# Prefetching the residual input tiles two units ahead on the sync queue

A Trainium2 kernel in raw Bass, reviewed for correctness before it was run.

## The reference

~~~python
import numpy as np
import jax
import jax.numpy as jnp
def _softmax(x, axis=-1):
    return jax.nn.softmax(x, axis=axis)
def _gelu(x):
    return jax.nn.gelu(x, approximate=True)
def _silu(x):
    return jax.nn.silu(x)
def _sigmoid(x):
    return jax.nn.sigmoid(x)
def _layernorm(x, axis=-1, eps=1e-05):
    m = jnp.mean(x, axis=axis, keepdims=True)
    v = jnp.var(x, axis=axis, keepdims=True)
    return (x - m) / jnp.sqrt(v + eps)
def _scatter_add(tgt, idx, src, axis=0):
    return tgt.at[idx].add(src)
def _segment_sum(src, seg, n):
    return jax.ops.segment_sum(src, seg, n)
kernel_name = 'mk_xattn_ffn_d1_seqx_r8_9e6e47'
def setup_inputs(seed: int=0):
    np.random.seed(seed)
    _w = jnp.asarray
    def _rec_inputs():
        import jax
        import jax.numpy as jnp
        _rk = jax.random.key(seed)
        x = -0.0002928 + 1 * jax.random.normal(jax.random.fold_in(_rk, 1), (16, 128, 256), jnp.float32)
        _lenS = 128 - jax.random.randint(jax.random.fold_in(_rk, 7), (16,), 0, max(1, 128 // 4) + 1, jnp.int32)
        _lenS2 = 128 - jax.random.randint(jax.random.fold_in(_rk, 8), (16,), 0, max(1, 128 // 4) + 1, jnp.int32)
        fside_S2_0 = -0.00337071 + 1.01897 * jax.random.normal(jax.random.fold_in(_rk, 11), (128,), jnp.float32)
        _ctx_2048P = jax.random.normal(jax.random.fold_in(_rk, 12), (16, 16, 256), jnp.float32)
        _ctx_2048c = jax.random.dirichlet(jax.random.fold_in(_rk, 512), 0.3 * jnp.ones((16,), jnp.float32), (16, 128))
        _ctx_2048t = jnp.einsum('bsk,bkd->bsd', _ctx_2048c, _ctx_2048P)
        _ctx_2048t = _ctx_2048t * jax.lax.rsqrt(jnp.mean(jnp.square(_ctx_2048t)) + 1e-12) * 0.953939
        ctx_2048 = 0.000675642 + 1.00031 * (_ctx_2048t + 0.3 * jax.random.normal(jax.random.fold_in(_rk, 612), (16, 128, 256), jnp.float32))
        return (x, fside_S2_0, ctx_2048)
    x, fside_S2_0, ctx_2048 = _rec_inputs()
    def _L0_xattn_setup():
        import jax, jax.numpy as jnp
        import numpy as np
        key = jax.random.key(seed)
        ks = jax.random.split(key, 5)
        B, D, L, NH = (2, 128, 256, 8)
        H = D // NH
        return {'v': jax.random.normal(ks[0], (B, D, L), jnp.float32), 'k': jax.random.normal(ks[1], (H, L), jnp.float32) * 0.1, 'bias': jax.random.normal(ks[2], (D,), jnp.float32), 'x1': jax.random.normal(ks[3], (B, D, L), jnp.float32), 'x2': jax.random.normal(ks[4], (B, D, L), jnp.float32), 'num_heads': NH}
    _L0_xattn_all = _L0_xattn_setup()
    _L0_xattn_in = {k: v for k, v in _L0_xattn_all.items() if k in ('k',)}
    del _L0_xattn_all
    def _L0_ffn_setup():
        import jax, jax.numpy as jnp
        import numpy as np
        DIM = 256
        INTER = 176
        E = 16
        TOPK = 4
        G = 4
        TOPK_G = 2
        N_SHARED = 2
        SHARED_INTER = N_SHARED * INTER
        ROUTE_SCALE = 1.0
        def _moe_forward(x, Wg, W1, W3, W2, Ws1, Ws3, Ws2):
            B, S, D = x.shape
            xt = x.reshape(-1, D)
            T = xt.shape[0]
            scores = jax.nn.softmax(xt @ Wg.T, axis=-1)
            sg = scores.reshape(T, G, E // G)
            group_scores = sg.max(axis=-1)
            gidx = jax.lax.top_k(group_scores, TOPK_G)[1]
            gmask = jax.nn.one_hot(gidx, G, dtype=jnp.float32).sum(axis=1) > 0
            masked = jnp.where(gmask[:, :, None], sg, -jnp.inf).reshape(T, E)
            topi = jax.lax.top_k(masked, TOPK)[1]
            weights = jnp.take_along_axis(scores, topi, axis=1) * ROUTE_SCALE
            combine = jnp.zeros((T, E), xt.dtype).at[jnp.arange(T)[:, None], topi].add(weights)
            h = jax.nn.silu(jnp.einsum('td,eid->eti', xt, W1)) * jnp.einsum('td,eid->eti', xt, W3)
            expert_out = jnp.einsum('eti,edi->etd', h, W2)
            y = jnp.einsum('etd,te->td', expert_out, combine)
            z = jax.nn.silu(xt @ Ws1.T) * (xt @ Ws3.T) @ Ws2.T
            return (y + z).reshape(B, S, D)
        key = jax.random.key(seed)
        ks = jax.random.split(key, 8)
        s = 0.02
        x = jax.random.normal(ks[0], (1, 256, DIM), dtype=jnp.float32)
        Wg = jax.random.normal(ks[1], (E, DIM), dtype=jnp.float32) * s
        W1 = jax.random.normal(ks[2], (E, INTER, DIM), dtype=jnp.float32) * s
        W3 = jax.random.normal(ks[3], (E, INTER, DIM), dtype=jnp.float32) * s
        W2 = jax.random.normal(ks[4], (E, DIM, INTER), dtype=jnp.float32) * s
        Ws1 = jax.random.normal(ks[5], (SHARED_INTER, DIM), dtype=jnp.float32) * s
        Ws3 = jax.random.normal(ks[6], (SHARED_INTER, DIM), dtype=jnp.float32) * s
        Ws2 = jax.random.normal(ks[7], (DIM, SHARED_INTER), dtype=jnp.float32) * s
        return {'x': x, 'Wg': Wg, 'W1': W1, 'W3': W3, 'W2': W2, 'Ws1': Ws1, 'Ws3': Ws3, 'Ws2': Ws2}
    _L0_ffn_all = _L0_ffn_setup()
    _L0_ffn_in = {k: v for k, v in _L0_ffn_all.items() if k in ('Wg', 'W1', 'W3', 'W2', 'Ws1', 'Ws3', 'Ws2')}
    del _L0_ffn_all
    return {'x': x, 'fside_S2_0': fside_S2_0, 'ctx_2048': ctx_2048, 'L0_xattn_k': _L0_xattn_in['k'], 'L0_ffn_Wg': _L0_ffn_in['Wg'], 'L0_ffn_W1': _L0_ffn_in['W1'], 'L0_ffn_W3': _L0_ffn_in['W3'], 'L0_ffn_W2': _L0_ffn_in['W2'], 'L0_ffn_Ws1': _L0_ffn_in['Ws1'], 'L0_ffn_Ws3': _L0_ffn_in['Ws3'], 'L0_ffn_Ws2': _L0_ffn_in['Ws2']}
def reference(x, fside_S2_0, ctx_2048, L0_xattn_k, L0_ffn_Wg, L0_ffn_W1, L0_ffn_W3, L0_ffn_W2, L0_ffn_Ws1, L0_ffn_Ws3, L0_ffn_Ws2):
    import jax
    import jax.numpy as jnp
    def _L0_xattn_ref(v, k, bias, x1, x2, num_heads):
        import jax, jax.numpy as jnp
        import numpy as np
        B, D, L = v.shape
        H = D // num_heads
        fft_size = 2 * L
        vr = v.reshape(B, H, num_heads, L)
        x1r = x1.reshape(B, H, num_heads, L)
        x2r = x2.reshape(B, H, num_heads, L)
        kv = vr[:, :, :, None, :] * x2r[:, :, None, :, :]
        k_f = jnp.fft.rfft(k.astype(jnp.float32), n=fft_size)
        y = jnp.fft.irfft(jnp.fft.rfft(kv, n=fft_size) * k_f[None, :, None, None, :], n=fft_size)[..., :L]
        skip = bias.astype(jnp.float32).reshape(H, num_heads)[None, :, :, None, None]
        y = y + kv * skip
        out = jnp.einsum('bhijl,bhil->bhjl', y, x1r)
        return out.reshape(B, D, L)
    def _L0_ffn_ref(x, Wg, W1, W3, W2, Ws1, Ws3, Ws2):
        import jax, jax.numpy as jnp
        import numpy as np
        DIM = 256
        INTER = 176
        E = 16
        TOPK = 4
        G = 4
        TOPK_G = 2
        N_SHARED = 2
        SHARED_INTER = N_SHARED * INTER
        ROUTE_SCALE = 1.0
        def _moe_forward(x, Wg, W1, W3, W2, Ws1, Ws3, Ws2):
            B, S, D = x.shape
            xt = x.reshape(-1, D)
            T = xt.shape[0]
            scores = jax.nn.softmax(xt @ Wg.T, axis=-1)
            sg = scores.reshape(T, G, E // G)
            group_scores = sg.max(axis=-1)
            gidx = jax.lax.top_k(group_scores, TOPK_G)[1]
            gmask = jax.nn.one_hot(gidx, G, dtype=jnp.float32).sum(axis=1) > 0
            masked = jnp.where(gmask[:, :, None], sg, -jnp.inf).reshape(T, E)
            topi = jax.lax.top_k(masked, TOPK)[1]
            weights = jnp.take_along_axis(scores, topi, axis=1) * ROUTE_SCALE
            combine = jnp.zeros((T, E), xt.dtype).at[jnp.arange(T)[:, None], topi].add(weights)
            h = jax.nn.silu(jnp.einsum('td,eid->eti', xt, W1)) * jnp.einsum('td,eid->eti', xt, W3)
            expert_out = jnp.einsum('eti,edi->etd', h, W2)
            y = jnp.einsum('etd,te->td', expert_out, combine)
            z = jax.nn.silu(xt @ Ws1.T) * (xt @ Ws3.T) @ Ws2.T
            return (y + z).reshape(B, S, D)
        return _moe_forward(x, Wg, W1, W3, W2, Ws1, Ws3, Ws2)
    x = x + _L0_xattn_ref(_layernorm(x, axis=-1), L0_xattn_k, fside_S2_0, ctx_2048, ctx_2048, 8)
    x = x + _L0_ffn_ref(_layernorm(x, axis=-1), L0_ffn_Wg, L0_ffn_W1, L0_ffn_W3, L0_ffn_W2, L0_ffn_Ws1, L0_ffn_Ws3, L0_ffn_Ws2)
    return x
_drawn_inputs = setup_inputs
def setup_inputs(seed=0):
    import zlib
    import numpy as np
    out = dict(_drawn_inputs(seed))
    spreads = {}
    factors = {'L0_ffn_Wg': 8.0,
     'L0_ffn_W1': 8.0,
     'L0_ffn_W3': 8.0,
     'L0_ffn_W2': 8.0,
     'L0_ffn_Ws1': 8.0,
     'L0_ffn_Ws3': 8.0,
     'L0_ffn_Ws2': 8.0}
    for name, (base, spread) in spreads.items():
        noise = np.random.default_rng([zlib.crc32(name.encode()), seed]).standard_normal(out[name].shape)
        drawn = base * np.exp(spread * noise) if base else spread * noise
        out[name] = jnp.asarray(drawn.astype(out[name].dtype))
    for name, factor in factors.items():
        out[name] = (out[name] * factor).astype(out[name].dtype)
    return out
~~~

## The kernel before

This version passed the check below.

Parts that the change does not touch are left out, as marked.

~~~python
from contextlib import ExitStack
import numpy as np
import concourse.bass as bass
from concourse import mybir
ALU = mybir.AluOpType
ACT = mybir.ActivationFunctionType
AX_X = mybir.AxisListType.X
F32 = mybir.dt.float32
BF16 = mybir.dt.bfloat16
I32 = mybir.dt.int32
U32 = mybir.dt.uint32
P = 128
B, D, L = 16, 128, 256
H, C = 16, 8
HH = H // 2
UNITS = B * D // P
LB = L // P
KV = HH * P
EPS = 1e-5
E, TOPK, G = 16, 4, 4
GE = E // G
TOP_G = 2
INTER = 176
HI = INTER // 2
NSH = 2
TOK = B * D
REGION = TOK + P
TILES = TOK * TOPK // P + E
ROW = L + 2 * E
SW = NSH * INTER
CHUNKS = tuple((c, min(P, SW - c)) for c in range(0, SW, P))
GT = 4
GROUPS = UNITS // GT
BATCHES = 2
TB = UNITS // BATCHES
ROUTE0 = TB + 2
KEEP_WARM = 16
SCATTER0 = ROUTE0 + 5
LATE = 4
FIN = 8
DEPTH = 4
HEADS = (0, 4, 1, 5)
def build(nc, x_d, ctx_d, ctxt_d, ctxr_d, k_d, bias_d, wg_d, w13_d, w2_d, ws13_d, ws2_d, out_d):
    kpad_d = nc.dram_tensor("kpad_scratch", (H, 3 * P), F32, kind="Internal").ap()
    rows_d = nc.dram_tensor("rows_scratch", ((E + 1) * REGION, ROW), F32, kind="Internal").ap()
    y_d = nc.dram_tensor("y_scratch", (TOPK * TOK + 2 * E * P, L), F32, kind="Internal").ap()
    with ExitStack() as ctx:
        def sb(name, shape, dt=F32):
            return ctx.enter_context(nc.sbuf_tensor(name, shape, dt))
        def sem(name):
            return ctx.enter_context(nc.semaphore(name))
        bank = [ctx.enter_context(nc.psum_tensor(f"bank{i}", [P, 512], F32)) for i in range(8)]
        w13 = sb("w13", [P, E, LB, 2 * INTER])
        ws13 = sb("ws13", [P, LB, 2, SW])
        ws2 = sb("ws2", [P, len(CHUNKS), L])
        w2 = sb("w2", [HI, E, 2, L])
        wg = sb("wg", [P, LB, E])
        toep = sb("toep", [P, H, L])
        ctx_rep = sb("ctx_rep", [P, 2, HH, L])
        kv = sb("kv", [P, 2, LB, KV])
        prod = sb("prod", [P, 4, 2, L])
        ctx_n = sb("ctx_n", [P, 2, L])
        ctx_tr = sb("ctx_tr", [P, 2, LB, P])
        v = sb("v", [P, 2, L])
        vc = sb("vc", [P, 2, L])
        xn = sb("xn", [P, 2, L])
        xn_tr = sb("xn_tr", [P, 2, LB, P])
        resid = sb("resid", [P, UNITS, L])
        rows = sb("rows", [P, UNITS, ROW])
        xn_tr_all = sb("xn_tr_all", [P, UNITS, LB, P])
        logits = sb("logits", [P, UNITS, E])
        st1 = sb("st1", [P, 2, 16])
        st2 = sb("st2", [P, 2, 16])
        neg_half = sb("neg_half", [P, 1])
        ident = sb("ident", [P, P])
        sum_i = sb("sum_i", [P, 2, 32])
        blocks = sb("blocks", [P, P])
        skip_w = sb("skip_w", [P, 2, P])
        bias_c = sb("bias_c", [P, 2])
        before = sb("before", [P, P], BF16)
        ones = sb("ones", [P, P], BF16)
        low = sb("low", [P, G, G])
        io_e = sb("io_e", [P, E])
        io_tok = sb("io_tok", [P, UNITS])
        io_reg = sb("io_reg", [P, E])
        io_j = sb("io_j", [1, E])
        io_t = sb("io_t", [1, TILES])
        pad_row = sb("pad_row", [P, 2, ROW])
        top8 = sb("top8", [P, UNITS, 8])
        top_i = sb("top_i", [P, UNITS, 8], U32)
        sel_bf = sb("sel_bf", [P, UNITS, E], BF16)
        slot_i = sb("slot_i", [P, UNITS, TOPK], I32)
        tile_e = sb("tile_e", [1, TILES], I32)
        tile_row = sb("tile_row", [1, TILES + DEPTH], I32)
        pad_at = sb("pad_at", [1, E], I32)
        skip = vc
        zeros = prod[0:H, :, :, :].rearrange("p g h l -> p (g h l)")[:, 0:P - 1]
        kv_flat = kv[:].rearrange("p q b n -> p (q b n)")
        late = w13[:, E - LATE:E, :, :].rearrange("p e b n -> p (e b n)")
        tmp = [late, ctx_rep[:].rearrange("p q h l -> p (q h l)")]
        wide_m = kv_flat[0:1, 2048:2048 + TILES * E].rearrange("p (t e) -> p t e", e=E)
        meta = kv_flat[0:1, 2048 + TILES * E:2048 + TILES * (E + 6)].rearrange("p (i t) -> p i t", i=6)
        tf = toep[:].rearrange("p h l -> p (h l)")
        cut = [0]
        def carve(n):
            cut[0] += n
            return tf[:, cut[0] - n:cut[0]]
        xg = [carve(ROW) for _ in range(DEPTH)]
        x_tr = [carve(L).rearrange("p (b n) -> p b n", b=LB) for _ in range(2)]
        act1 = [carve(INTER) for _ in range(2)]
        hid = [carve(INTER) for _ in range(2)]
        hid_tr = [carve(2 * P)[0:HI, :].rearrange("p (b n) -> p b n", b=2) for _ in range(2)]
        y_sb = [carve(L) for _ in range(DEPTH)]
        gate_c = [carve(2) for _ in range(DEPTH)]
        act_s = [kv_flat[:, 3 * GT * P:4 * GT * P], prod[:, 0, :, :].rearrange("p h l -> p (h l)")]
        hid_s = [mem.rearrange("p (c n) -> p c n", c=len(CHUNKS))
                 for mem in (tmp[1][:, 2560:2560 + 3 * GT * P], kv_flat[:, 0:3 * GT * P])]
        dest_i = [sb(f"dest_i{i}", [P, 1], I32) for i in range(DEPTH)]
        fin = [mem[:, TOPK * L * i:TOPK * L * (i + 1)].rearrange("p (k l) -> p k l", k=TOPK)
               for mem in (ctx_rep[:].rearrange("p q h l -> p (q h l)"),
                           xn_tr_all[:].rearrange("p u b n -> p (u b n)")) for i in range(FIN // 2)]
        fin_a, fin_b, fin_o = ([kv_flat[:, (3 * i + n) * L:(3 * i + n + 1) * L] for i in range(DEPTH)]
                               for n in range(3))
        y_ps = [bank[i][:, :].rearrange("p (h l) -> p h l", h=2) for i in range(4)]
        o_ps = bank[4][:, 0:L]
        g_ps = bank[5][:, 0:L]
        tr_ps = bank[6][:, 0:L].rearrange("p (b n) -> p b n", b=LB)
        xn_ps = bank[7][:, 0:L].rearrange("p (b n) -> p b n", b=LB)
        logit_ps = bank[7][:, 0:E]
        rank_ps = [bank[i][:, at:at + TB * E].rearrange("p (t e) -> p t e", e=E) for i, at in ((5, 256), (6, 0))]
        count_ps = bank[6][:, 256:256 + UNITS * E].rearrange("p (t e) -> p t e", e=E)
        up_ps = [bank[i][:, 0:2 * INTER] for i in (0, 1)]
        ht_ps = [bank[i][0:HI, 0:2 * P].rearrange("p (b n) -> p b n", b=2) for i in (2, 3)]
        dn_ps = [bank[i][:, 0:L] for i in (4, 5)]
        xt_ps = [bank[i][:, 0:L].rearrange("p (b n) -> p b n", b=LB) for i in (6, 7)]
        wait_taken = sem("wait_taken")
        k_in, k_zero, toep_in = sem("k_in"), sem("k_zero"), [sem(f"toep_in{n}") for n in range(4)]
        bias_in, wg_in, wsh_in, w_in = sem("bias_in"), sem("wg_in"), sem("wsh_in"), sem("w_in")
        x0_in, x_in = sem("x0_in"), [sem("x_in0"), sem("x_in1")]
        ctr_in, cn_in, cr_in = ([sem(f"{n}{q}") for q in range(2)] for n in ("ctx_tr_in", "ctx_n_in", "ctx_rep_in"))
        const = sem("const")
        skipw_ready, sums_ready = sem("skipw_ready"), sem("sums_ready")
        s1a, s1b, s1c, s1d = sem("bn1"), sem("mean1"), sem("vareps1"), sem("rstd1")
        v_ready, vc_ready, vt_ps = sem("v_ready"), sem("vc_ready"), sem("vt_ps")
        kv0_ready, kv1_ready = sem("kv0_ready"), sem("kv1_ready")
        conv_done, prod_ready, even_done, sum_done = sem("conv_done"), sem("prod_ready"), sem("even_done"), sem("sum_done")
        g_done, skip_ready, xa_ready, resid_ready = sem("g_done"), sem("skip_ready"), sem("xa_ready"), sem("resid_ready")
        s2a, s2b, s2c, s2d, s2e = sem("bn2"), sem("mean2"), sem("vareps2"), sem("rstd2"), sem("shift2")
        xn_ready, row_ready, xt_done, xnt_ready, xnt_all = (
            sem("xn_ready"), sem("row_ready"), sem("xt_done"), sem("xnt_ready"), sem("xnt_all"))
        logits_done, logits_ready = sem("logits_done"), sem("logits_ready")
        r = sem("route_step")
        counted, pad_ready = sem("counted"), sem("pad_ready")
        mx_sub, exp_done, sel_ready, rank_done, slots_ready, map_ready = (
            sem("mx_sub"), sem("exp_done"), sem("sel_ready"), sem("rank_done"), sem("slots_ready"), sem("map_ready"))
        scattered, padded = sem("scattered"), sem("padded")
        s_up, s_silu, s_hid, s_down = sem("shared_up"), sem("shared_silu"), sem("shared_hid"), sem("shared_down")
        rows_in = [sem(f"rows_in{b}") for b in range(DEPTH)]
        xtr_ps, xtr_ready, up_done, silu_done, hid_ready, ht_done, htr_ready, dn_done = (
            sem("xtr_ps"), sem("xtr_ready"), sem("up_done"), sem("silu_done"), sem("hid_ready"), sem("ht_done"),
            sem("htr_ready"), sem("dn_done"))
        gate_ready, dest_ready, z_added, y_ready = sem("gate_ready"), sem("dest_ready"), sem("z_added"), sem("y_ready")
        tail_in = [sem(f"tail_in{b}") for b in range(DEPTH)]
        y_sent = [sem(f"y_sent{b}") for b in range(DEPTH)]
        fin_in = [sem(f"fin_in{b}") for b in range(FIN)]
        fa, fb, fc, fo = sem("fin_a"), sem("fin_b"), sem("fin_c"), sem("fin_o")
        out_sent = [sem(f"out_sent{b}") for b in range(DEPTH)]
        block = ctx.enter_context(nc.Block())
        def v_forward(q):
            part = v[:, q, :]
            return bass.AP(part.tensor, part.offset + P - 1, [list(part.ap[0]), [P, LB], [-1, P]])
        def at_least(eng, s, n):
            if isinstance(n, int) and n <= 0:
                return
            eng.wait_ge(s, n)
        def part(eng):
            eng.sem_inc(wait_taken, 1)
        def units(eng, step, between):
            for u in range(4):
                step(u, u % 2, u // 2 + 1 + u % 2, u == 0, False)
            with eng.Fori(2, ROUTE0 // 2) as it:
                step(it * 2, 0, it + 1, False, False)
                step(it * 2 + 1, 1, it + 2, False, False)
            for u in range(ROUTE0, UNITS):
                between(u)
                step(u, u % 2, u // 2 + 1 + u % 2, False, u == UNITS - 1)
            between(UNITS)
        def routed(eng, step):
            for t in range(2 * DEPTH):
                step(t, t % DEPTH, t // DEPTH)
            with eng.Fori(2, TILES // DEPTH - 1) as it:
                for b in range(DEPTH):
                    step(it * DEPTH + b, b, it)
            for b in range(DEPTH):
                step(TILES - DEPTH + b, b, TILES // DEPTH - 1)
        def tail_tile(t):
            return isinstance(t, int) and t > TILES - DEPTH
        C_IDENT, C_SUM, C_BLOCKS, C_ALL = 3, 4, 7, 18
        @block.sync
        def _(sp):
            def load(u, q, what=None):
                late = not (isinstance(u, int) and u < 2)
                if late:
                    sp.dma_start(resid[:, bass.ds(u, 1), :].rearrange("p a l -> p (a l)"),
                                 x_d[bass.ds(u, 1)].rearrange("a p l -> (a p) l")).then_inc(x_in[q], 16)
                    sp.wait_ge(kv0_ready, u - 1)
                    sp.wait_ge(kv1_ready, u - 1)
                if what in ("tr", None):
                    sp.dma_start(ctx_tr[:, q, :, :].rearrange("p b n -> p (b n)"),
                                 ctxt_d[bass.ds(u, 1)].rearrange("a p n -> (a p) n")).then_inc(ctr_in[q], 16)
                if late:
                    sp.wait_ge(skip_ready, u - 1)
                    sp.wait_ge(vc_ready, u - 1)
                if what in ("n", None):
                    sp.dma_start(ctx_n[:, q, :],
                                 ctx_d[bass.ds(u, 1)].rearrange("a p l -> (a p) l")).then_inc(cn_in[q], 16)
                if late:
                    sp.wait_ge(prod_ready, (u - 1) * 4)
                src = ctxr_d[bass.ds(u, 1)].rearrange("a g n -> (a g) n")
                src = src.unsqueeze(1).to_broadcast([2 * C, C, HH * L])
                if what in ("rep", None):
                    sp.dma_start(ctx_rep[:, q, :, :].rearrange("p h l -> p (h l)"), src).then_inc(cr_in[q], 16)
            def load_expert(e, landed):
                sp.dma_start(w13[:, bass.ds(e, 1), :, :].rearrange("p a b n -> p (a b n)"),
                             w13_d[:, bass.ds(e, 1), :, :].rearrange("p a b n -> p (a b n)")).then_inc(landed, 16)
                sp.dma_start(w2[:, bass.ds(e, 1), :, :].rearrange("p a b n -> p (a b n)"),
                             w2_d[:, bass.ds(e, 1), :, :].rearrange("p a b n -> p (a b n)")).then_inc(landed, 16)
            sp.dma_start(resid[:, 0:2, :], x_d[0:2].rearrange("u p l -> p u l")).then_inc(x0_in, 16)
            sp.dma_start(kpad_d[:, P - 1:P - 1 + L], k_d).then_inc(k_in, 16)
            sp.wait_ge(k_zero, 1)
            sp.dma_start(kpad_d[:, 0:P - 1], zeros).then_inc(k_in, 16)
            load(0, 0, "tr")
            load(0, 0, "n")
            sp.wait_ge(k_in, 32)
            def load_toep(q):
                for part in range(2):
                    h = q * HH + part * HH // 2
                    first = kpad_d[h:h + HH // 2, 0:L]
                    window = bass.AP(first.tensor, first.offset, [[1, P], [3 * P, HH // 2], [1, L]])
                    sp.dma_start(toep[:, h:h + HH // 2, :], window).then_inc(toep_in[2 * q + part], 16)
            load_toep(0)
            load(0, 0, "rep")
            sp.dma_start(bias_c[:], bias_d).then_inc(bias_in, 16)
            load(1, 1, "tr")
            load(1, 1, "n")
            load_toep(1)
            load(1, 1, "rep")
            sp.dma_start(wg[:], wg_d).then_inc(wg_in, 16)
            with sp.Fori(1, (E - LATE) // 2) as it:
                load(it * 2, 0)
                load_expert(it * 2, w_in)
                load(it * 2 + 1, 1)
                load_expert(it * 2 + 1, w_in)
            for u in range(E - LATE, UNITS):
                load(u, u % 2)
                if u == E - LATE:
                    sp.dma_start(ws13[:], ws13_d).then_inc(wsh_in, 16)
                elif u == E - LATE + 1:
                    sp.dma_start(ws2[:, 0:2, :], ws2_d[0:2 * P].rearrange("(c p) l -> p c l", p=P)).then_inc(wsh_in, 16)
                    sp.dma_start(ws2[0:SW - 2 * P, 2, :], ws2_d[2 * P:]).then_inc(wsh_in, 16)
                else:
                    load_expert(u - (E - LATE + 2), w_in)
            sp.wait_ge(slots_ready, 1)
            with sp.Fori(E - LATE, E) as e:
                load_expert(e, w_in)
            sp.wait_ge(pad_ready, 1)
            with sp.Fori(0, E) as e:
                at = sp.value_load(pad_at[0:1, bass.ds(e, 1)], min_val=0, max_val=E * REGION)
                sp.dma_start(rows_d[bass.ds(at, P)], pad_row[:, 0, :]).then_inc(padded, 16)
            sp.dma_start(rows_d[E * REGION:E * REGION + P], pad_row[:, 1, :]).then_inc(padded, 16)
            sp.wait_ge(map_ready, 1)
            sp.wait_ge(padded, 16 * (E + 1))
            sp.wait_ge(scattered, 16 * UNITS * TOPK)
            def gather(t, b, before):
                if tail_tile(t):
                    at = sp.value_load(tile_row[0:1, t:t + 1], min_val=0, max_val=E * REGION)
                    sp.dma_start(rows[:, b, :], rows_d[bass.ds(at, P)]).then_inc(tail_in[b], 16)
                    return
                if not (isinstance(t, int) and t < DEPTH):
                    sp.wait_ge(xtr_ps, t - (DEPTH - 1))
                    sp.wait_ge(dest_ready, t - (DEPTH - 1))
                at = sp.value_load(tile_row[0:1, bass.ds(t, 1)], min_val=0, max_val=E * REGION)
                sp.dma_start(xg[b], rows_d[bass.ds(at, P)]).then_inc(rows_in[b], 16)
            routed(sp, gather)
            sends = [sp.value_load(tile_row[0:1, TILES + b:TILES + b + 1], min_val=16 * (TOPK * UNITS // DEPTH),
                                   max_val=16 * (TILES // DEPTH)) for b in range(DEPTH)]
            for b in range(DEPTH):
                sp.wait_ge(y_sent[b], sends[b])
            y_v = y_d[0:TOPK * TOK].rearrange("(k n) l -> n k l", k=TOPK)
            def final(u):
                if u >= FIN:
                    sp.wait_ge(fa, u - FIN + 1)
                    sp.wait_ge(fb, u - FIN + 1)
                sp.dma_start(fin[u % FIN], y_v[u * P:(u + 1) * P]).then_inc(fin_in[u % FIN], 16)
            def store(u):
                sp.wait_ge(fo, u + 1)
                sp.dma_start(out_d[u], fin_o[u % DEPTH]).then_inc(out_sent[u % DEPTH], 16)
            for u in range(FIN):
                sp.wait_ge(y_ready, TILES - 8 + u)
                final(u)
            for u in range(FIN, UNITS):
                final(u)
                store(u - FIN)
            for u in range(UNITS - FIN, UNITS):
                store(u)
            for b in range(DEPTH):
                sp.wait_ge(out_sent[b], 16 * (UNITS // DEPTH))
                sp.wait_ge(y_sent[b], 16 * (TILES // DEPTH))
        @block.scalar
        def _(act):
            def normal(u, q):
                act.wait_ge(s2e, u + 1)
                if not (isinstance(u, int) and u < 2):
                    act.wait_ge(xt_done, u - 1)
                part(act)
                nc.scalar.activation(xn[:, q, :], resid[:, bass.ds(u, 1), :].rearrange("p a l -> p (a l)"),
                                     ACT.Identity, bias=st2[:, q, 10:11], scale=st2[:, q, 9:10]).then_inc(xn_ready, 1)
                nc.scalar.activation(rows[:, bass.ds(u, 1), 0:L].rearrange("p a l -> p (a l)"),
                                     resid[:, bass.ds(u, 1), :].rearrange("p a l -> p (a l)"),
                                     ACT.Identity, bias=st2[:, q, 10:11], scale=st2[:, q, 9:10]).then_inc(row_ready, 1)
            def copy_xn(u, q):
                act.wait_ge(xt_done, u + 1)
                if not (isinstance(u, int) and u < 2):
                    act.wait_ge(logits_done, u - 1)
                nc.scalar.activation(xn_tr[:, q, :, :], xn_ps, ACT.Copy).then_inc(xnt_ready, 1)
                nc.scalar.activation(xn_tr_all[:, bass.ds(u, 1), :, :].rearrange("p a b n -> p (a b) n"), xn_ps,
                                     ACT.Copy).then_inc(xnt_all, 1)
            def copy_logits(u):
                act.wait_ge(logits_done, u + 1)
                part(act)
                nc.scalar.activation(logits[:, bass.ds(u, 1), :].rearrange("p a e -> p (a e)"), logit_ps,
                                     ACT.Copy).then_inc(logits_ready, 1)
            def step(u, q, landed, first, last):
                second = not (isinstance(u, int) and u < 2)
                if second:
                    copy_xn(u - 2, q)
                if second:
                    copy_logits(u - 2)
                if not first:
                    normal(u - 1, 1 - q)
            def exponentials(b):
                act.wait_ge(mx_sub, b + 1)
                nc.scalar.activation(tmp[b][:, TB * E:2 * TB * E], tmp[b][:, 0:TB * E], ACT.Exp).then_inc(exp_done, 1)
            def between(u):
                if u == ROUTE0 + 1:
                    exponentials(0)
            units(act, step, between)
            def src_tr(w, p):
                if not (isinstance(w, int) and w < 2):
                    act.wait_ge(up_done, w - 1)
                act.wait_ge(xtr_ps, w + 1)
                nc.scalar.activation(x_tr[p], xt_ps[p], ACT.Copy).then_inc(xtr_ready, 1)
            def silu(w, p):
                act.wait_ge(up_done, w + 1)
                if not (isinstance(w, int) and w < 2):
                    act.wait_ge(hid_ready, w - 1)
                nc.scalar.activation(act1[p], up_ps[p][:, 0:INTER], ACT.Silu).then_inc(silu_done, 1)
            def store_y(t, p, b, before):
                act.wait_ge(dn_done, t + 1)
                at_least(act, y_sent[b], before * 16)
                nc.scalar.activation(y_sb[b], dn_ps[p], ACT.Copy).then_inc(y_ready, 1)
            def silu_shared(s):
                rows_c = CHUNKS[s % len(CHUNKS)][1]
                act.wait_ge(s_up, s + 1)
                if s >= 2:
                    act.wait_ge(s_hid, s - 1)
                nc.scalar.activation(act_s[s % 2][0:rows_c, :], bank[2 * (s % 2)][0:rows_c, :], ACT.Silu
                                     ).then_inc(s_silu, 1)
            act.wait_ge(sum_done, UNITS)
            silu_shared(0)
            copy_xn(UNITS - 2, 0)
            copy_logits(UNITS - 2)
            normal(UNITS - 1, 1)
            silu_shared(1)
            copy_xn(UNITS - 1, 1)
            silu_shared(2)
            copy_logits(UNITS - 1)
            exponentials(1)
            nc.scalar.preload_act_table(ACT.Silu)
            for s in range(3, GROUPS * len(CHUNKS)):
                silu_shared(s)
            src_tr(0, 0)
            def routed_step(t, b, before):
                p = b % 2
                silu(t, p)
                if not (isinstance(t, int) and t == TILES - 1):
                    src_tr(t + 1, 1 - p)
                if not (isinstance(t, int) and t < 2):
                    store_y(t - 2, p, (b - 2) % DEPTH, before if b >= 2 else before - 1)
            routed(act, routed_step)
            store_y(TILES - 2, 0, DEPTH - 2, TILES // DEPTH - 1)
            store_y(TILES - 1, 1, DEPTH - 1, TILES // DEPTH - 1)
        @block.gpsimd
        def _(pool):
            n = [0]
            def done(ins):
                n[0] += 1
                ins.then_inc(const, 1)
                pool.wait_ge(const, n[0])
            nc.gpsimd.memset(zeros, 0.0).then_inc(k_zero, 1)
            done(nc.gpsimd.memset(neg_half[:], -0.5))
            done(nc.gpsimd.memset(ident[:], 0.0))
            done(nc.gpsimd.affine_select(out=ident[:], in_=ident[:], compare_op=ALU.not_equal, fill=1.0, base=0,
                                         pattern=[[-1, P]], channel_multiplier=1))
            done(nc.gpsimd.memset(sum_i[:], 0.0))
            done(nc.gpsimd.memset(blocks[:], 1.0))
            bv = blocks[:].rearrange("p (n j) -> p n j", j=C)
            done(nc.gpsimd.affine_select(out=bv, in_=bv, compare_op=ALU.is_ge, fill=0.0, base=0,
                                         pattern=[[-C, P // C], [0, C]], channel_multiplier=1))
            done(nc.gpsimd.affine_select(out=bv, in_=bv, compare_op=ALU.is_ge, fill=0.0, base=C - 1,
                                         pattern=[[C, P // C], [0, C]], channel_multiplier=-1))
            def rstd1(u, q):
                pool.wait_ge(s1c, u + 1)
                nc.gpsimd.tensor_tensor(st1[:, q, 9:10], st1[:, q, 8:9], neg_half[:], ALU.pow).then_inc(s1d, 1)
            def rstd2(u, q):
                pool.wait_ge(s2c, u + 1)
                nc.gpsimd.tensor_tensor(st2[:, q, 9:10], st2[:, q, 8:9], neg_half[:], ALU.pow).then_inc(s2d, 1)
            def v_ctx(u, q, landed):
                pool.wait_ge(v_ready, u + 1)
                if not (isinstance(u, int) and u < 2):
                    pool.wait_ge(resid_ready, u - 1)
                pool.wait_ge(cn_in[q], landed * 16)
                nc.gpsimd.tensor_tensor(vc[:, q, :].rearrange("p (b n) -> p b n", b=LB), v_forward(q),
                                        ctx_n[:, q, :].rearrange("p (b n) -> p b n", b=LB), ALU.mult).then_inc(vc_ready, 1)
            def x_work(u, q):
                pool.wait_ge(xa_ready, u + 1)
                pool.wait_ge(skip_ready, u + 1)
                rv = resid[:, bass.ds(u, 1), :].rearrange("p a l -> p (a l)")
                nc.gpsimd.tensor_tensor(rv, rv, skip[:, q, :], ALU.add).then_inc(resid_ready, 1)
            def step(u, q, landed, first, last):
                if not last:
                    rstd1(u + 1, 1 - q)
                if not first:
                    x_work(u - 1, 1 - q)
                if not last:
                    v_ctx(u + 1, 1 - q, landed)
                if not first:
                    rstd2(u - 1, 1 - q)
            def scatter(u):
                pool.wait_ge(slots_ready, u // TB + 1)
                pool.wait_ge(row_ready, u + 1)
                for k in range(TOPK):
                    pool.indirect_dma_start(
                        rows_d, bass.IndirectOffsetOnAxis(ap=slot_i[:, u, k:k + 1].bitcast(U32), axis=0),
                        rows[:, u, :], None).then_inc(scattered, 16)
            def routing_constants():
                done(nc.gpsimd.memset(ones[:], 1.0))
                done(nc.gpsimd.affine_select(out=before[:], in_=ones[:], compare_op=ALU.is_gt, fill=0.0, base=0,
# ... lines 449 to 484 left out
            for u in range(UNITS):
                pool.wait_ge(fin_in[u % FIN], 16 * (u // FIN + 1))
                if u >= DEPTH:
                    pool.wait_ge(fo, u - DEPTH + 1)
                nc.gpsimd.tensor_tensor(fin_b[u % DEPTH], fin[u % FIN][:, 3, :], resid[:, u, :],
                                        ALU.add).then_inc(fb, 1)
        @block.vector
        def _(dve):
            def tile(u):
                return resid[:, bass.ds(u, 1), :].rearrange("p a l -> p (a l)")
            def spread1(u, q, landed):
                if isinstance(u, int) and u < 2:
                    dve.wait_ge(x0_in, 16)
                else:
                    dve.wait_ge(x_in[q], (landed - 1) * 16)
                    part(dve)
                nc.vector.bn_stats(st1[:, q, 0:6], tile(u)).then_inc(s1a, 1)
# ... lines 502 to 617 left out
            NE = TB * E
# ... lines 619 to 788 left out
            def add_z(u):
                dve.wait_ge(s_down, u + 1)
                nc.vector.tensor_tensor(resid[:, u, :], dn_ps[u % 2], resid[:, u, :], ALU.add).then_inc(z_added, 1)
            def take(t, b, before):
                if tail_tile(t):
# ... lines 794 to 798 left out
                if not (isinstance(t, int) and t < DEPTH):
                    dve.wait_ge(hid_ready, t + (1 - DEPTH))
                    dve.wait_ge(y_sent[b], before * 16)
                e = dve.value_load(tile_e[0:1, bass.ds(t, 1)], min_val=0, max_val=E - 1)
                nc.vector.tensor_copy(gate_c[b][:, 0:1], src[:, bass.ds(e + L, 1)]).then_inc(gate_ready, 1)
                nc.vector.tensor_copy(dest_i[b][:, 0:1], src[:, bass.ds(e + (L + E), 1)]).then_inc(dest_ready, 1)
            add_x(UNITS - 1, 1)
            spread2(UNITS - 1, 1)
# ... lines 807 to 877 left out
        def _(pe):
# ... lines 879 to 966 left out
            def up(t, p, b):
                pe.reg_load(expert_of[b], tile_e[0:1, bass.ds(t, 1)])
                e = pe.snap(expert_of[b], min_val=0, max_val=E - 1)
                if not (isinstance(t, int) and t < 2):
                    pe.wait_ge(hid_ready, t - 1)
                pe.wait_ge(xtr_ready, t + 1)
                for blk in range(LB):
                    last = nc.tensor.matmul(up_ps[p], x_tr[p][:, blk, :],
                                            w13[:, bass.ds(e, 1), blk, :].rearrange("p a n -> p (a n)"),
                                            start=blk == 0, stop=blk == LB - 1)
                last.then_inc(up_done, 1)
# ... lines 978 to 1018 left out
            def down(t, p, b):
# ... lines 1020 to 1023 left out
                for c in range(2):
                    last = nc.tensor.matmul(dn_ps[p], hid_tr[p][:, c, :],
                                            w2[:, bass.ds(e, 1), c, :].rearrange("p a n -> p (a n)"),
                                            start=c == 0, stop=c == 1)
                last.then_inc(dn_done, 1)
# ... lines 1029 to 1074 left out
def kernel(x, fside_S2_0, ctx_2048, L0_xattn_k, L0_ffn_Wg, L0_ffn_W1, L0_ffn_W3, L0_ffn_W2, L0_ffn_Ws1, L0_ffn_Ws3,
# ... lines 1076 to 1085 left out
    arrays = {
        "x_in": tiles(x),
        "ctx_in": ctx_u,
        "ctxt_in": ctx_u.reshape(UNITS, P, LB, P)[:, :, :, ::-1].transpose(0, 3, 2, 1).reshape(UNITS, P, L),
# ... lines 1090 to 1100 left out
    ins = [nc.dram_tensor(n, a.shape, mybir.dt.from_np(a.dtype), kind="ExternalInput").ap() for n, a in arrays.items()]
    out = nc.dram_tensor("out", (UNITS, P, L), F32, kind="ExternalOutput").ap()
# ... lines 1103 to 1107 left out
~~~

## The change

The load of each unit's x tile into `resid` is moved out of `load` into a helper, `load_x`, and issued `AHEAD = 2` units early, so the first LayerNorm of a unit need not wait for a transfer issued in the same trip. `resid` has a separate slice for every unit, so the early loads need no buffer to be freed. Units 2 and 3 are primed before the loop, each later `load(u, q)` requests unit u + 2, and the last two trips request nothing. AHEAD is even, so each unit keeps its parity semaphore `x_in[q]` and the consumer's wait values do not change.

~~~diff
--- before.py
+++ after.py
@@ -38,8 +38,9 @@
 SCATTER0 = ROUTE0 + 5
 LATE = 4
 FIN = 8
 DEPTH = 4
+AHEAD = 2
 HEADS = (0, 4, 1, 5)
 def build(nc, x_d, ctx_d, ctxt_d, ctxr_d, k_d, bias_d, wg_d, w13_d, w2_d, ws13_d, ws2_d, out_d):
     kpad_d = nc.dram_tensor("kpad_scratch", (H, 3 * P), F32, kind="Internal").ap()
     rows_d = nc.dram_tensor("rows_scratch", ((E + 1) * REGION, ROW), F32, kind="Internal").ap()
@@ -197,13 +198,16 @@
             return isinstance(t, int) and t > TILES - DEPTH
         C_IDENT, C_SUM, C_BLOCKS, C_ALL = 3, 4, 7, 18
         @block.sync
         def _(sp):
+            def load_x(u, q):
+                sp.dma_start(resid[:, bass.ds(u, 1), :].rearrange("p a l -> p (a l)"),
+                             x_d[bass.ds(u, 1)].rearrange("a p l -> (a p) l")).then_inc(x_in[q], 16)
             def load(u, q, what=None):
                 late = not (isinstance(u, int) and u < 2)
                 if late:
-                    sp.dma_start(resid[:, bass.ds(u, 1), :].rearrange("p a l -> p (a l)"),
-                                 x_d[bass.ds(u, 1)].rearrange("a p l -> (a p) l")).then_inc(x_in[q], 16)
+                    if not (isinstance(u, int) and u + AHEAD >= UNITS):
+                        load_x(u + AHEAD, q)
                     sp.wait_ge(kv0_ready, u - 1)
                     sp.wait_ge(kv1_ready, u - 1)
                 if what in ("tr", None):
                     sp.dma_start(ctx_tr[:, q, :, :].rearrange("p b n -> p (b n)"),
@@ -244,8 +248,10 @@
             load(1, 1, "tr")
             load(1, 1, "n")
             load_toep(1)
             load(1, 1, "rep")
+            for u in range(2, 2 + AHEAD):
+                load_x(u, u % 2)
             sp.dma_start(wg[:], wg_d).then_inc(wg_in, 16)
             with sp.Fori(1, (E - LATE) // 2) as it:
                 load(it * 2, 0)
                 load_expert(it * 2, w_in)
~~~

## The check

The check is the build for the chip, then a run in the instruction-level simulator with its race detector on. The run must end, and the outputs must be finite and agree with the reference within bounds. The ways it can end:

A. it passes
B. a data race: two accesses to the same memory (SBUF, PSUM or DRAM) that nothing orders, a PSUM bank conflict among them
C. a semaphore race: a wait that different increments can meet, or an increment or clear that is not ordered with a wait and can change what the wait sees
D. deadlock or hang: instructions wait on each other for ever, whether the build finds the cycle, the simulator stops, or the run times out
E. NaN or inf turns up in an output or on the way
F. wrong values: finite, but they differ from the reference by more than the check allows
G. a read of memory that was never written or still holds another tile's data, or an access out of bounds
H. the build refuses the kernel: no space, an operand or instruction that the hardware rules do not allow, or a check of the builder such as low-precision accumulation
I. the chip stops the program with an error

## The review, before the run

**Coverage.** UNITS is 16. Units 0 and 1 arrive through `x0_in`. The priming loop loads 2 and 3, and `Fori(1, 6)` runs u = 2..11 and loads 4..13. The tail u = 12..15 loads 14 and 15, and the guard `u + AHEAD >= UNITS` skips 16 and 17. Each tile is loaded once, and `bass.ds(u, 1)` stays in range for both `resid` and `x_d`.

**Totals.** `x_in[0]` gets units 2, 4, ..., 14, which is 7 × 16 = 112. The last wait on it is for unit 14: `step(13)` has landed = 8, and `(landed - 1) * 16` = 112. Parity 1 works the same way. No wait lacks increments, so a hang is unlikely.

**Memory.** `resid` is `[P, UNITS, L]`, is not aliased in the shown code, and no slice is reused before its load. `x_d` is read only. The moved DMA keeps its shape and dtype. Numerics are unchanged.

**Ordering of `x_in[q]`: the least trusted place.** The only visible gate on the tile is in `spread1`: `dve.wait_ge(x_in[q], (landed - 1) * 16)`, followed by `bn_stats` on `tile(u)`. For unit 2 that is `x_in[0] >= 16`, for unit 4 it is 32. Such an intermediate threshold identifies a particular transfer only if no later transfer on that semaphore is in flight when the wait is taken.

Before the change this held. The x load of unit u was issued at the head of `load(u)`, after `load(u-1)` had passed `sp.wait_ge(prod_ready, (u - 2) * 4)`. That count means DVE finished the products of unit u-3. The `landed` convention indicates that the same DVE step takes `spread1(u-2)`; the body is partly hidden, so its place ahead of the products is inferred. On that reading, the previous wait on the parity was over before the next increment could start.

Now the sync queue issues this sequence:
- `load_x(2, 0)`, adding 16 to `x_in[0]`.
- `load_x(3, 1)`, adding 16 to `x_in[1]`.
- the `wg` load.
- at it = 1, `load(2, 0)` first issues `load_x(4, 0)`, adding 16 to `x_in[0]`.

The first wait inside `load(2, 0)`, `sp.wait_ge(kv0_ready, u - 1)`, comes after `load_x(4, 0)`. Nothing makes sync wait for unit 2's tile or for DVE to take its wait. Both transfers can be in flight while DVE waits for `x_in[0] >= 16`.

The Trainium skill's page "DMA: Bandwidth & Descriptors" says the 16 is made of separate engine completions, that DMAs from one issuing engine do not complete in FIFO order, and that two in-flight DMAs sharing a semaphore can satisfy a wait early. For example, 10 completions of unit 2 and 6 of unit 4 reach 16 while part of `resid[:, 2, :]` is still arriving.

This recurs for units 3 and 5 on `x_in[1]`. At the head of `load(u)`, the preceding product wait covers only units up to u-3, hence `spread1(u-2)`. The wait for unit u is unproven while u+2 is issued on the same parity. An even AHEAD keeps the counts right but puts both transfers on one semaphore.

The rest of the kernel avoids this shape. `toep_in` has four semaphores; `fin_in`, `y_sent` and `out_sent` have one per slot; `tail_in[b]` separates the ungated last gathers from `rows_in[b]`. `k_in` is shared, but its shown wait is for the whole 32.

**Which failure comes first.** The ambiguous threshold should be reported as a semaphore race. The same weakness could appear as a data race between the DMA write and `bn_stats`. If the simulator completed the DMAs in order and the detector accepted that, the run would pass.

**A repair** would use four semaphores indexed by u % 4 with matching thresholds, or delay `load_x(u + 2)` until unit u's wait is known to be taken.

A 8%, B 6%, C 82%, D 1%, E 0.5%, F 1%, G 1%, H 0.4%, I 0.1%.

Forecast: C.

## The result

The version failed with a semaphore race.

~~~text
SemaphoreRace: DVE (I-1629) waits for semaphore $112 x_in0 >= 16, which can be met by SP (I-68) (incremented it to 16) and also by SP (I-90) (incremented it to 32): on hardware the wait may pass after either.
~~~

## The repair

A later version passed the same check. Against the failing version:

~~~diff
--- before.py
+++ after.py
@@ -196,22 +196,23 @@
                 step(TILES - DEPTH + b, b, TILES // DEPTH - 1)
         def tail_tile(t):
             return isinstance(t, int) and t > TILES - DEPTH
         C_IDENT, C_SUM, C_BLOCKS, C_ALL = 3, 4, 7, 18
         @block.sync
         def _(sp):
             def load_x(u, q):
                 sp.dma_start(resid[:, bass.ds(u, 1), :].rearrange("p a l -> p (a l)"),
                              x_d[bass.ds(u, 1)].rearrange("a p l -> (a p) l")).then_inc(x_in[q], 16)
-            def load(u, q, what=None):
+            def load(u, q, pair, what=None):
                 late = not (isinstance(u, int) and u < 2)
                 if late:
                     if not (isinstance(u, int) and u + AHEAD >= UNITS):
+                        sp.wait_ge(x_in[q], 16 * pair)
                         load_x(u + AHEAD, q)
                     sp.wait_ge(kv0_ready, u - 1)
                     sp.wait_ge(kv1_ready, u - 1)
                 if what in ("tr", None):
                     sp.dma_start(ctx_tr[:, q, :, :].rearrange("p b n -> p (b n)"),
                                  ctxt_d[bass.ds(u, 1)].rearrange("a p n -> (a p) n")).then_inc(ctr_in[q], 16)
                 if late:
                     sp.wait_ge(skip_ready, u - 1)
                     sp.wait_ge(vc_ready, u - 1)
@@ -227,44 +228,44 @@
             def load_expert(e, landed):
                 sp.dma_start(w13[:, bass.ds(e, 1), :, :].rearrange("p a b n -> p (a b n)"),
                              w13_d[:, bass.ds(e, 1), :, :].rearrange("p a b n -> p (a b n)")).then_inc(landed, 16)
                 sp.dma_start(w2[:, bass.ds(e, 1), :, :].rearrange("p a b n -> p (a b n)"),
                              w2_d[:, bass.ds(e, 1), :, :].rearrange("p a b n -> p (a b n)")).then_inc(landed, 16)
             sp.dma_start(resid[:, 0:2, :], x_d[0:2].rearrange("u p l -> p u l")).then_inc(x0_in, 16)
             sp.dma_start(kpad_d[:, P - 1:P - 1 + L], k_d).then_inc(k_in, 16)
             sp.wait_ge(k_zero, 1)
             sp.dma_start(kpad_d[:, 0:P - 1], zeros).then_inc(k_in, 16)
-            load(0, 0, "tr")
-            load(0, 0, "n")
+            load(0, 0, 0, "tr")
+            load(0, 0, 0, "n")
             sp.wait_ge(k_in, 32)
             def load_toep(q):
                 for part in range(2):
                     h = q * HH + part * HH // 2
                     first = kpad_d[h:h + HH // 2, 0:L]
                     window = bass.AP(first.tensor, first.offset, [[1, P], [3 * P, HH // 2], [1, L]])
                     sp.dma_start(toep[:, h:h + HH // 2, :], window).then_inc(toep_in[2 * q + part], 16)
             load_toep(0)
-            load(0, 0, "rep")
+            load(0, 0, 0, "rep")
             sp.dma_start(bias_c[:], bias_d).then_inc(bias_in, 16)
-            load(1, 1, "tr")
-            load(1, 1, "n")
+            load(1, 1, 0, "tr")
+            load(1, 1, 0, "n")
             load_toep(1)
-            load(1, 1, "rep")
+            load(1, 1, 0, "rep")
             for u in range(2, 2 + AHEAD):
                 load_x(u, u % 2)
             sp.dma_start(wg[:], wg_d).then_inc(wg_in, 16)
             with sp.Fori(1, (E - LATE) // 2) as it:
-                load(it * 2, 0)
+                load(it * 2, 0, it)
                 load_expert(it * 2, w_in)
-                load(it * 2 + 1, 1)
+                load(it * 2 + 1, 1, it)
                 load_expert(it * 2 + 1, w_in)
             for u in range(E - LATE, UNITS):
-                load(u, u % 2)
+                load(u, u % 2, u // 2)
                 if u == E - LATE:
                     sp.dma_start(ws13[:], ws13_d).then_inc(wsh_in, 16)
                 elif u == E - LATE + 1:
                     sp.dma_start(ws2[:, 0:2, :], ws2_d[0:2 * P].rearrange("(c p) l -> p c l", p=P)).then_inc(wsh_in, 16)
                     sp.dma_start(ws2[0:SW - 2 * P, 2, :], ws2_d[2 * P:]).then_inc(wsh_in, 16)
                 else:
                     load_expert(u - (E - LATE + 2), w_in)
             sp.wait_ge(slots_ready, 1)
             with sp.Fori(E - LATE, E) as e:
~~~

## Which parts matter

Each of these was run through the same check:

- only the part of the repair at lines 256 to 261 (from `load(it * 2, 0)`) of the failing version: was refused by the build ("AssertionError: assertion failed: val.is_instance_of::<PyInt>() /   line 1109, in kernel: build(nc, *ins, out) /   line 200, in build: @block.sync")
- the repair without its part at lines 209 to 209 (from `load_x(u + AHEAD, q)`) of the failing version: failed with a semaphore race, as before
- the repair without its part at lines 236 to 237 (from `load(0, 0, "tr")`) of the failing version: failed with a data race ("RaceCondition: Single-core race (core 0) / WRITE(ctx_tr) without proper synchronization with prior op WRITE(ctx_tr) that updates ctx_tr_in0 to 16, but this WRITE only waited on ctx_tr_in0 >= 0. Both are SDMA packets (numbered per (queue, engine) ring, over the whole run, in the order their producers registered them): prior is packets on HWDGE queue of SP (qSPDynamicHW) engines 0,1,2,3,4,5,6,7,8,9,10,11,12,13,14,15 (#3 on engine 0); current is packets on HWDGE queue of SP (qSPDynamicHW) engines 0,1,2,3,4,5,6,7,8,9,10,11,12,13,14,15 (#6 on engine 0): same ")
- the repair without its part at lines 246 to 251 (from `load(0, 0, "rep")`) of the failing version: failed with a data race ("RaceCondition: Single-core race (core 0) / WRITE(ctx_tr) without proper synchronization with prior op WRITE(ctx_tr) that updates ctx_tr_in0 to 16, but this WRITE only waited on ctx_tr_in0 >= 0. Both are SDMA packets (numbered per (queue, engine) ring, over the whole run, in the order their producers registered them): prior is packets on HWDGE queue of SP (qSPDynamicHW) engines 0,1,2,3,4,5,6,7,8,9,10,11,12,13,14,15 (#3 on engine 0); current is packets on HWDGE queue of SP (qSPDynamicHW) engines 0,1,2,3,4,5,6,7,8,9,10,11,12,13,14,15 (#7 on engine 0): same ")

## Why

**Fault.** Each parity semaphore `x_in[q]` carries every x transfer of its parity from unit 2 on, and DVE tells the transfers apart only by the count. In the printed code only `load_x` increments `x_in`. In code order on `x_in[0]`, the priming loop `for u in range(2, 2 + AHEAD): load_x(u, u % 2)` issues unit 2. Next, at it = 1, `load(it * 2, 0)` is `load(2, 0)`, whose first act is `load_x(u + AHEAD, q)`, which is unit 4. These are the increments to 16 and to 32, so the message's I-68 is unit 2's transfer and I-90 is unit 4's on that trip.

Between the two, the sync queue issues unit 3's x load and the `wg` load and waits for nothing. The earlier waits in its stream, `sp.wait_ge(k_zero, 1)` and `sp.wait_ge(k_in, 32)`, concern a GpSimd memset and other transfers. The waits on `kv0_ready` and `kv1_ready` stand after `load_x(4, 0)`. Both transfers can therefore be in flight together.

The wait in the message, `x_in0 >= 16`, fits `dve.wait_ge(x_in[q], (landed - 1) * 16)` in `spread1` with landed = 2. Unit 1's step in `units` passes 1 // 2 + 1 + 1 = 2, and the tile of that parity is unit 2. The DVE step that makes the call is left out, so this is an inference from the threshold and from GpSimd's matching `v_ctx(u + 1, 1 - q, landed)`.

A transfer adds its 16 in pieces, one per finishing DMA engine (the Trainium skill, "DMA: Bandwidth & Descriptors"). Ten pieces of unit 2 and six of unit 4 also make 16, with part of unit 2 still missing. The same shape returns for units 3 and 5 on `x_in[1]`. At the head of `load(3, 1)` no wait in the printed code proves that unit 3's tile landed when unit 5 is issued on the same parity. The message names only the first case.

**Repair.** The working line is `sp.wait_ge(x_in[q], 16 * pair)` before `load_x(u + AHEAD, q)`, with `pair` equal to u // 2. At that point parity q has had exactly `pair` transfers issued (units 2 to 2·pair for q = 0, and 3 to 2·pair + 1 for q = 1). The new wait asks for the whole total and is itself unambiguous. No piece of unit u + 2 can now be added before unit u has landed completely.

DVE need not have taken its wait by then. If it comes later, the count is already high enough and the tile is complete. This is a real ordering on the issuing engine, so it cures the fault instead of silencing the check.

The runs of parts agree. The repair without that line fails with the semaphore race as before. The remaining edits only carry `pair`:

- The edits to the calls for units 0 and 1 keep `"tr"`, `"n"` and `"rep"` in the place of `what`. Without either group, a string lands in `pair`, `what` falls to `None`, and each such call issues all three loads. That matches the second unordered `WRITE(ctx_tr)`, a race made by the half-applied repair and not the original fault.
- The loop calls alone, with the old signature, put a loop value where `what` stands, and the build refused it. The message does not name the failing operation, though the comparison `what in ("tr", None)` is the likely one.

**Not settled.** Four semaphores indexed by u % 4 were not run. No run shows what the added wait costs in time, or whether values would have come out wrong.

## On a chip

It can do harm: the page "DMA: Bandwidth & Descriptors" of the Trainium skill reports, for two in-flight DMAs sharing one semaphore, a wait passing early and partly stale data being read on trn2. Here `bn_stats` could read part of `resid[:, 2, :]` before it arrives, but only if DVE stands at its wait before unit 2's transfer has landed completely. No run shown tells how often that happens.

## The review in hindsight

The review was right in letter and in place. The deciding step was writing out the sync queue in issue order: `load_x(2, 0)`, `load_x(3, 1)`, `wg`, then `load_x(4, 0)` ahead of the first wait in `load(2, 0)`. It set this against the threshold 16 on `x_in[0]`, which is the pair of increments the message names. It also did not let correct totals, 112 on the semaphore against a last wait of 112, stand as proof that intermediate waits were sound.

One statement was too strict: the threshold identifies a transfer "only if no later transfer on that semaphore is in flight when the wait is taken". The same idea returns in its second suggested repair, to delay until unit u's wait "is known to be taken". The passing repair waits only until unit u's transfer has landed. Unit u + 2 may then be in flight when DVE takes its wait, and the check accepts it, because the threshold was already met by the right transfer alone. The condition to test is that the earlier transfer is complete before the later one is issued.

## What to carry to other kernels

When a load is moved earlier, recount how many DMAs can be in flight on each semaphore; matching totals and matching parity do not make an intermediate threshold safe. For every wait on a count that a later DMA will exceed, look for a line that forbids the next increment until the count stands at that value. If there is none, one way is to have the issuing engine wait for the full count issued so far before the next DMA on that semaphore; this shows the earlier DMAs complete, but not that another engine has finished reading what they loaded, so a reused buffer still needs its readers ordered. One semaphore per in-flight slot is another way.
